# A change to a kernel

A Trainium2 kernel in Tile for eight cores. Each change is traced through the code before it is run; then its result is given, and at the end why.

## The inputs

From the reference program:

~~~python
kernel_name = 'mk_seq_postln_d1_jaxref_r4_c9e7ab'
_drawn_inputs = setup_float32
def setup_float32(seed: int=0):
    np.random.seed(seed)
    _w = jnp.asarray
    def _L0_attn_setup():
        import jax, jax.numpy as jnp
        import numpy as np
        B, T, D_MODEL, D_STATE = (8, 512, 256, 64)
        key = jax.random.key(0)
        ks = jax.random.split(key, 11)
        def lecun(k, shape):
            fan_in = shape[0]
            return jax.random.normal(k, shape, jnp.float32) / jnp.sqrt(jnp.float32(fan_in))
        return {'x': jax.random.normal(ks[0], (B, T, D_MODEL), jnp.float32), 'W_in': lecun(ks[1], (D_MODEL, D_STATE)), 'b_in': jnp.zeros((D_STATE,), jnp.float32), 'W_gate': lecun(ks[2], (D_MODEL, D_MODEL)), 'b_gate': jnp.zeros((D_MODEL,), jnp.float32), 'A': lecun(ks[3], (D_STATE, D_STATE)), 'Bm': lecun(ks[4], (D_STATE, D_STATE)), 'C': lecun(ks[5], (D_MODEL, D_STATE)), 'D': lecun(ks[6], (D_MODEL, D_STATE)), 'W_out': lecun(ks[7], (D_MODEL, D_MODEL)), 'b_out': jnp.zeros((D_MODEL,), jnp.float32)}
    _L0_attn_in = _L0_attn_setup()
    def _L0_ffn_setup():
        import jax, jax.numpy as jnp
        import numpy as np
        def _binarize(w):
            alpha = jax.lax.stop_gradient(jnp.mean(jnp.abs(w), axis=1, keepdims=True))
            bw = alpha * jnp.sign(w)
            return w + jax.lax.stop_gradient(bw - w)
        key = jax.random.key(0)
        k1, k2, k3, k4, k5 = jax.random.split(key, 5)
        D, H = (256, 1024)
        x = jax.random.normal(k1, (64, 196, D), dtype=jnp.float32)
        w1 = jax.random.normal(k2, (H, D), dtype=jnp.float32) * 0.02
        b1 = jax.random.normal(k3, (H,), dtype=jnp.float32) * 0.02
        w2 = jax.random.normal(k4, (D, H), dtype=jnp.float32) * 0.02
        b2 = jax.random.normal(k5, (D,), dtype=jnp.float32) * 0.02
        return {'x': x, 'w1': w1, 'b1': b1, 'w2': w2, 'b2': b2}
    _L0_ffn_in = _L0_ffn_setup()
    _d = {'L0_attn_x': _L0_attn_in['x'], 'L0_attn_W_in': _L0_attn_in['W_in'], 'L0_attn_b_in': _L0_attn_in['b_in'], 'L0_attn_W_gate': _L0_attn_in['W_gate'], 'L0_attn_b_gate': _L0_attn_in['b_gate'], 'L0_attn_A': _L0_attn_in['A'], 'L0_attn_Bm': _L0_attn_in['Bm'], 'L0_attn_C': _L0_attn_in['C'], 'L0_attn_D': _L0_attn_in['D'], 'L0_attn_W_out': _L0_attn_in['W_out'], 'L0_attn_b_out': _L0_attn_in['b_out'], 'L0_ffn_w1': _L0_ffn_in['w1'], 'L0_ffn_b1': _L0_ffn_in['b1'], 'L0_ffn_w2': _L0_ffn_in['w2'], 'L0_ffn_b2': _L0_ffn_in['b2']}
    _x0 = _d['L0_attn_x']
    _d['L0_attn_x'] = jax.random.normal(jax.random.fold_in(jax.random.key(0), 1), (2, 4096, 256), dtype=_x0.dtype)
    del _x0
    return _d
def setup_float32(seed=0):
    import zlib
    import numpy as np
    out = dict(_drawn_inputs(seed))
    spreads = {'L0_attn_b_in': (0.0, 0.52), 'L0_attn_b_gate': (0.0, 0.727), 'L0_attn_b_out': (0.0, 0.1)}
    factors = {'L0_ffn_b1': 8.0, 'L0_ffn_b2': 2.923}
    for name, (base, spread) in spreads.items():
        noise = np.random.default_rng([zlib.crc32(name.encode()), seed]).standard_normal(out[name].shape)
        drawn = base * np.exp(spread * noise) if base else spread * noise
        out[name] = jnp.asarray(drawn.astype(out[name].dtype))
    for name, factor in factors.items():
        out[name] = (out[name] * factor).astype(out[name].dtype)
    return out
def setup_inputs():
    return {k: jnp.asarray(v).astype(jnp.bfloat16) for k, v in setup_float32(0).items()}
~~~

## The kernel

This version passes the check below.

~~~python
import ml_dtypes
import numpy as np
import concourse.bass as bass
import concourse.tile as tile
from concourse import mybir
from concourse.libnrt import PhysicalAddress, logical_to_physical_core_id
from concourse.masks import make_identity
from concourse.replica_groups import get_dma_mask_from_physical
BF = mybir.dt.bfloat16
F16 = mybir.dt.float16
F32 = mybir.dt.float32
AF = mybir.ActivationFunctionType
OP = mybir.AluOpType
AX = mybir.AxisListType
NT = 1024
L = 8
C = 128
HC = 3
WARM = 18
HALF = 64
UC = HALF + HC
EPS = 1e-5
PAY = 0
TOL = 2.0 ** -7
BIG = 3e38
TINY = 2.0 ** -126
NDUMMY = 4
PIECES = tuple((i, i + 1) for i in range(L))
PO = (0, 1, 2, 0, 1, 3, 2, 0)
def input_shard_spec():
    return {}
def kernel(tc, ins, outs):
    nc = tc.nc
    x = ins["L0_attn_x"]
    xf = x[:, :, :].rearrange("b t d -> (b t) d")
    of = outs[0][:, :, :].rearrange("b t d -> (b t) d")
    pid = nc.sync.partition_id()
    live = np.ones(8, np.float32)
    live[[0, 4]] = 0.0
    mtab = nc.inline_tensor(np.repeat(live[:, None], 64, 1))
    hal = HC * L
    ht = np.zeros((8, hal, hal + L * UC), np.float32)
    ht[:, :, 0:hal] = live[:, None, None] * np.eye(hal)
    mr = np.ones((8, 2, L, UC), np.float32)
    mr[:, 0, :, 0:HC] = live[:, None, None]
    ht[:, 0:2, hal:] = mr.reshape(8, 2, L * UC)
    htab = nc.inline_tensor(ht.astype(ml_dtypes.bfloat16))
    ftab = nc.inline_tensor(-np.eye(8, 1, dtype=np.float32))
    with tc.sbuf_pool(name="k", bufs=1) as kp, tc.psum_pool(name="ps", bufs=1) as pp, \
            tc.sbuf_pool(name="wk", bufs=4) as wk, tc.manual_schedule():
        body(tc, nc, ins, xf, of, pid, ftab, mtab, htab, kp, pp, wk)
def body(tc, nc, ins, xf, of, pid, ftab, mtab, htab, kp, pp, wk):
    def rows(nme):
        return ins[nme][:, :].rearrange("(k p) s -> p k s", p=128)
    def sb(shape, name, dt=BF):
        return kp.tile(shape, dt, name=name)
    win = sb([128, 2, 64], "win")
    w1 = sb([128, 8, 256], "w1")
    bm = sb([64, 64], "bm")
    am = sb([64, 64], "am")
    nc.scalar.dma_start(out=win[:], in_=rows("L0_attn_W_in"))
    nc.scalar.dma_start(out=bm[:], in_=ins["L0_attn_Bm"][:, :])
    nc.scalar.dma_start(out=am[:], in_=ins["L0_attn_A"][:, :])
    hm_t = sb([HC * L, HC * L + L * UC], "hm_t")
    pid_a = nc.scalar.partition_id()
    nc.scalar.dma_start(out=hm_t[:], in_=htab[bass.ds(pid_a, 1), :, :].rearrange("o p q -> (o p) q"))
    hd = hm_t[:, 0:HC * L]
    mrow = hm_t[0:2, HC * L:].rearrange("p (j c) -> p j c", j=L)
    ident = sb([128, 128], "ident")
    make_identity(nc, ident[:])
    bsel = sb([128, 2], "bsel")
    nc.gpsimd.memset(bsel[:], 0.0)
    for hf in range(2):
        nc.gpsimd.dma_start(out=bsel[hf * 64:hf * 64 + 64, hf:hf + 1], in_=ins["L0_attn_b_in"][:].unsqueeze(1))
    mask = sb([64, 1], "mask", F32)
    xs = sb([128, L, 256], "xs")
    xh = sb([HC * L, 256], "xh")
    xsrc = xf[bass.ds(pid * NT, NT), :].rearrange("(p j) d -> p j d", p=128)
    hbase = ((pid + 7) % 8) * NT + (NT - HC * L)
    nc.sync.dma_start(out=xs[:, 6:8, :], in_=xsrc[:, 6:8, :])
    nc.sync.dma_start(out=xh[:], in_=xf[bass.ds(hbase, HC * L), :])
    nc.sync.dma_start(out=xs[:, 0:3, :], in_=xsrc[:, 0:3, :])
    nc.sync.dma_start(out=xs[:, 3:6, :], in_=xsrc[:, 3:6, :])
    wg = sb([128, 2, 256], "wg")
    cdr = sb([128, 2, 2, 64], "cdr")
    wo = sb([128, 2, 256], "wo")
    w2 = sb([128, 2, 1024], "w2")
    nc.sync.dma_start(out=mask[:], in_=mtab[bass.ds(pid, 1), :].rearrange("o p -> p o"))
    nc.sync.dma_start(out=w1[:], in_=rows("L0_ffn_w1"))
    nc.sync.dma_start(out=w2[:], in_=rows("L0_ffn_w2"))
    nc.sync.dma_start(out=wo[:], in_=rows("L0_attn_W_out"))
    first = sb([1, 1], "first", F32)
    nc.sync.dma_start(out=first[:], in_=ftab[bass.ds(pid, 1), :])
    brow = sb([10, 128], "brow")
    bb = sb([128, 512], "bb")
    nc.gpsimd.dma_start(out=brow[0:2, :], in_=ins["L0_attn_b_gate"][:].rearrange("(k p) -> k p", p=128))
    nc.gpsimd.dma_start(out=brow[2:10, :], in_=ins["L0_ffn_b1"][:].rearrange("(k p) -> k p", p=128))
    nc.gpsimd.dma_start(out=bb[:, 0:256], in_=ins["L0_attn_b_out"][:].unsqueeze(0).broadcast_to([128, 256]))
    nc.gpsimd.dma_start(out=bb[:, 256:512], in_=ins["L0_ffn_b2"][:].unsqueeze(0).broadcast_to([128, 256]))
    scr = sb([128, 512], "scr")
    nc.vector.memset(scr[:], 0.0)
    tiny = sb([128, 8], "tiny", F32)
    nc.scalar.activation(tiny[:, 0:1], scr[:, 0:1], AF.Gelu)
    nc.scalar.dma_start(out=wg[:], in_=rows("L0_attn_W_gate"))
    nc.scalar.dma_start(out=cdr[:, 0, :, :], in_=rows("L0_attn_C"))
    nc.scalar.dma_start(out=cdr[:, 1, :, :], in_=rows("L0_attn_D"))
    bd = sb([128, 2, 128], "bd")
    nc.vector.memset(bd[:], 0.0)
    wbz = sb([128, 2, 2, 128], "wbz")
    nc.vector.memset(wbz[:], 0.0)
    cdz = sb([128, 2, 2, 256], "cdz")
    winz = sb([128, 2, 2, 128], "winz")
    nc.vector.memset(winz[:], 0.0)
    ident2 = sb([128, 128], "ident2")
    nc.gpsimd.tensor_scalar(ident2[:], ident[:], 2.0, None, OP.mult)
    dd = sb([128, 16], "dd", F32)
    nc.vector.memset(dd[:], 0.0)
    swp = sb([128, 128], "swp", F16)
    nc.gpsimd.tensor_copy(swp[:, 0:64], ident[:, 64:128])
    nc.gpsimd.tensor_copy(swp[:, 64:128], ident[:, 0:64])
    mhalf = sb([128, 2], "mhalf", F32)
    nc.vector.memset(mhalf[:], -0.5)
    nc.gpsimd.memset(cdz[:], 0.0)
    warm = pp.tile([128, 512], F32, name="warm", tag="P3")
    def dummy(n):
        for _ in range(n):
            nc.tensor.matmul(warm[:], scr[:, 0:128], scr[:], start=True, stop=True)
    dummy(NDUMMY)
    winT = sb([64, 2, 128], "winT")
    pw = pp.tile([64, 2, 128], BF, name="pwin", tag="a0")
    for k in range(2):
        nc.tensor.transpose(pw[:, k, :], win[:, k, :], ident[:])
    nc.vector.tensor_copy(winT[:], pw[:])
    dummy(1)
    pwb = pp.tile([128, 2, 64], F32, name="pwb", tag="a1")
    for k in range(2):
        nc.tensor.matmul(pwb[:, k, :], winT[:, k, :], bm[:], start=(k == 0), stop=(k == 1), skip_group_check=True)
    for hf in range(2):
        nc.vector.tensor_copy(bd[hf * 64:hf * 64 + 64, 0, hf * 64:hf * 64 + 64], bm[:])
    dummy(1)
    brb = sb([2, 128], "brb")
    pbb = pp.tile([2, 128], F32, name="pbb", tag="P0")
    nc.tensor.matmul(pbb[:], bsel[:], bd[:, 0, :], start=True, stop=True)
    for hf in range(2):
        nc.vector.tensor_copy(wbz[:, hf, :, hf * 64:hf * 64 + 64], pwb[:])
    nc.vector.tensor_copy(brb[:], pbb[:])
    dummy(1)
    bi32 = sb([128, 1], "bi32", F32)
    for hf in range(2):
        nc.gpsimd.tensor_copy(bd[hf * 64:hf * 64 + 64, 1, hf * 64:hf * 64 + 64], am[:])
    for hf in range(2):
        nc.gpsimd.tensor_copy(winz[:, hf, :, hf * 64:hf * 64 + 64], win[:])
        nc.gpsimd.tensor_copy(bi32[hf * 64:hf * 64 + 64, :], bsel[hf * 64:hf * 64 + 64, hf:hf + 1])
    xT = sb([128, 2, L, C + HC], "xT")
    us = sb([128, L, UC], "us")
    hx = {}
    def xtr_pe(a, b):
        hx[a] = pp.tile([128, 2, b - a, 128], BF, name="ptx", tag={6: "a0", 0: "a1", 3: "P1"}[a])
        for k in range(2):
            for j in range(a, b):
                nc.tensor.transpose(hx[a][:, k, j - a, :], xs[:, j, k * 128:(k + 1) * 128], ident[:])
    def xtr_ev(a, b):
        nc.vector.tensor_copy(xT[:, :, a:b, HC:], hx[a][:])
    def umm(a, b, tag):
        pu = pp.tile([128, b - a, UC], F32, name="pu", tag=tag)
        for k in range(2):
            for hf in range(2):
                nc.tensor.matmul(pu[:], winz[:, hf, k, :], xT[:, k, a:b, hf * HALF:hf * HALF + UC],
                                 start=(k == 0 and hf == 0), stop=(k == 1 and hf == 1))
        nc.vector.tensor_scalar(us[:, a:b, :], pu[:], bi32[:], None, OP.add)
    def umask(a, b):
        nc.vector.tensor_scalar(us[0:64, a:b, 0:HC], us[0:64, a:b, 0:HC], mask[0:64, :], None, OP.mult)
    hw = [sb([128, L, HALF], f"h{q}", F16) for q in range(HC + 1)]
    hm = hw[HC]
    pvs = [None] * (HC + 1)
    pvb = None
    START = HC * L - WARM
    def PV(q, a):
        return pvb if q == 1 and a >= 3 else pvs[q]
    def vdir(q, a, b, first, tag=None):
        nonlocal pvb
        if first:
            tl = pp.tile([128, L, HALF], F32, name="pv", tag=tag or f"v{q % 2}")
            if tag:
                pvb = tl
            else:
                pvs[q] = tl
        o = PV(q, a)[:, a:b, :]
        for k in range(2):
            for hf in range(2):
                c0 = hf * HALF + q
                nc.tensor.matmul(o, wbz[:, hf, k, :], xT[:, k, a:b, c0:c0 + HALF], start=(first and k == 0 and hf == 0), stop=False, skip_group_check=True)
        nc.tensor.matmul(o, brb[:], mrow[:, a:b, q:q + HALF], start=False, stop=False, skip_group_check=True)
    def vmm(q, a, b, first):
        if first:
            pvs[q] = pp.tile([128, L, HALF], F32, name="pv", tag=f"v{q % 2}")
        nc.tensor.matmul(pvs[q][:, a:b, :], bd[:, 0, :], us[:, a:b, q:q + HALF], start=first, stop=False, skip_group_check=True)
    def step(s):
        q, j = s // L, s % L
        if s > START:
            prev = hw[(s - 1) // L][:, (s - 1) % L, :]
            nc.tensor.matmul(PV(q, j)[:, j, :], bd[:, 1, :], prev, start=False, stop=(j == L - 1), skip_group_check=True)
        nc.scalar.activation(hw[q][:, j, :], PV(q, j)[:, j, :], AF.Tanh)
    b32 = sb([128, 10], "b32", F32)
    cd = sb([128, 2, 2, 2, 64], "cd")
    woh = sb([128, 2, 256], "woh")
    tg = sb([128, 2, L, C], "tg")
    qx = sb([128, 2, L, C], "qx")
    x2b = sb([128, L, 256], "x2b")
    sw1T = sb([128, 2, 1024], "sw1T")
    bw2T = sb([128, 8, 256], "bw2T")
    junk = sb([128, 256], "junk")
    s1 = sb([128, 8, 256], "s1")
    s2 = sb([128, 2, 1024], "s2")
    a1 = sb([128, 8], "a1", F32)
    a2 = sb([128, 2, 4], "a2", F32)
    a2s = sb([128, 2], "a2s", F32)
    bbh = sb([128, 256], "bbh")
    Ps = [None] * 4
    def kw(tag):
        d = pp.tile([128, 512], F32, name="kw", tag=tag)
        nc.tensor.matmul(d[:], scr[:, 0:128], scr[:], start=True, stop=True)
    def f_bias():
        pbt = pp.tile([128, 10], BF, name="pbt", tag="a0")
        nc.tensor.transpose(pbt[:], brow[:], ident[0:10, 0:10])
        nc.vector.tensor_scalar(b32[:, 0:2], pbt[:, 0:2], 0.5, None, OP.mult)
        nc.vector.tensor_copy(b32[:, 2:10], pbt[:, 2:10])
    def f_cdup():
        for dup in range(2):
            nc.gpsimd.tensor_copy(cd[:, :, :, dup, :], cdr[:])
    def f_cd():
        pc = pp.tile([128, 2, 256], BF, name="pc", tag="a1")
        for i in range(2):
            for m in range(2):
                nc.tensor.transpose(pc[:, i, m * 128:m * 128 + 128], cd[:, i, m, :, :].rearrange("p a s -> p (a s)"), ident[:])
        for hf in range(2):
            nc.vector.tensor_copy(cdz[hf * 64:hf * 64 + 64, :, hf, :], pc[hf * 64:hf * 64 + 64, :, :])
    gt = {}
    def f_gate(g, m, k, tag):
        gs = slice(g * 4, g * 4 + 4)
        if k == 0:
            gt[g, m] = pp.tile([128, 4, C], F32, name="pg", tag=tag)
        nc.tensor.matmul(gt[g, m][:], wg[:, k, m * 128:m * 128 + 128], xT[:, k, gs, HC:], start=(k == 0), stop=(k == 1))
    def f_gact(g, m, h):
        js = slice(g * 4 + h * 2, g * 4 + h * 2 + 2)
        nc.scalar.activation(tg[:, m, js, :], gt[g, m][:, h * 2:h * 2 + 2, :], AF.Tanh, bias=b32[:, m:m + 1], scale=0.5)
    tm = sb([128, 2, L, C], "tm")
    def f_qx(g, m):
        gs = slice(g * 4, g * 4 + 4)
        nc.vector.tensor_scalar(tm[:, m, gs, :], tg[:, m, gs, :], -1.0, 1.0, OP.mult, OP.add)
        nc.gpsimd.tensor_tensor(qx[:, m, gs, :], tm[:, m, gs, :], xT[:, m, gs, HC:], OP.mult)
    def f_x2b(j):
        nc.gpsimd.tensor_tensor(x2b[:, j, :], xs[:, j, :], bbh[:], OP.add)
    def f_woh():
        nc.gpsimd.tensor_scalar(woh[:], wo[:], 0.5, None, OP.mult)
    def f_P(p):
        Ps[p] = pp.tile([128, 2, 2, 128], F32, name="P", tag=f"P{p}")
        for m in range(2):
            for hf in range(2):
                nc.tensor.matmul(Ps[p][:, m, :, hf * 64:hf * 64 + 64], cdz[:, 1, hf, m * 128:m * 128 + 128],
                                 us[:, 2 * p:2 * p + 2, HC:], start=(m == 0 and hf == 0), stop=False, skip_group_check=True)
    def f_sgn1():
        nc.vector.tensor_scalar(s1[:], w1[:], -TINY, TINY, OP.max, OP.min)
    def f_sgn2():
        nc.vector.tensor_scalar(s2[:], w2[:], BIG, 1.0, OP.mult, OP.min)
    def f_abs1s(t):
        nc.scalar.activation(junk[:], w1[:, t, :], AF.Abs, scale=1.0 / 256, accum_out=a1[:, t:t + 1])
    def f_abs2(k, t):
        nc.scalar.activation(junk[:], w2[:, k, t * 256:t * 256 + 256], AF.Abs, scale=1.0 / 1024, accum_out=a2[:, k, t:t + 1])
    def f_abs2v(t):
        nc.vector.tensor_reduce(a2[:, 1, t:t + 1], w2[:, 1, t * 256:t * 256 + 256], AX.X, OP.add, apply_absolute_value=True)
    def f_a2(k):
        nc.vector.tensor_reduce(a2s[:, k:k + 1], a2[:, k, :], AX.X, OP.add)
        if k == 1:
            nc.vector.tensor_scalar(a2s[:, 1:2], a2s[:, 1:2], 1.0 / 1024, None, OP.mult)
    def f_scale2(k):
        nc.vector.tensor_scalar(s2[:, k, :], s2[:, k, :], -1.0, a2s[:, k:k + 1], OP.max, OP.mult)
    w1p = {}
    def f_w1T(k, hh, tag):
        pw = pp.tile([128, 4, 128], BF, name="pw", tag=tag)
        for t in range(4):
            nc.tensor.transpose(pw[:, t, :], s1[:, hh * 4 + t, k * 128:k * 128 + 128], ident[:])
        w1p[k, hh] = pw
    def f_w1e(k, hh):
        nc.vector.tensor_scalar(sw1T[:, k, hh * 512:hh * 512 + 512].rearrange("p (t f) -> p t f", t=4), w1p[k, hh][:],
                                1.0 / TINY, None, OP.mult)
    def f_w2T(k, hh, tag):
        pw = pp.tile([128, 4, 128], BF, name="pw", tag=tag)
        for t in range(4):
            nc.tensor.transpose(pw[:, t, :], s2[:, k, (hh * 4 + t) * 128:(hh * 4 + t) * 128 + 128], ident[:])
        w1p[2 + k, hh] = pw
    def f_w2e(k, hh):
        nc.vector.tensor_copy(bw2T[:, hh * 4:hh * 4 + 4, k * 128:k * 128 + 128], w1p[2 + k, hh][:])
    def f_bb():
        nc.gpsimd.tensor_scalar(bbh[:], bb[:, 0:256], 0.5, None, OP.mult)
    fill = {s: [] for s in range(START, (HC + 1) * L)}
    def at(s, f, *a):
        fill[START + s].append(lambda: f(*a))
    for t, s in enumerate((4, 5, 6, 7, 8)):
        at(s, f_abs1s, t)
    gl = [(0, 0, 7), (0, 1, 9), (1, 0, 11), (1, 1, 14)]
    for i, (g, m, s) in enumerate(gl):
        for k in range(2):
            at(s + k, f_gate, g, m, k, ("P1", "P2")[i % 2])
            at(s + 2 + k, f_gact, g, m, k)
    at(1, vdir, 1, 0, 3, True)
    at(1, f_sgn1)
    at(2, vdir, 1, 3, 6, True, "P3")
    at(2, f_cdup)
    at(3, vdir, 1, 6, 8, False)
    at(3, f_bb)
    at(3, f_bias)
    at(4, umm, 3, 6, "P0")
    at(5, umm, 6, 8, "P2")
    at(6, umm, 0, 3, "P0")
    at(6, umask, 0, 8)
    at(8, f_cd)
    at(8, f_sgn2)
    at(9, vmm, 2, 0, 8, True)
    at(10, f_w1T, 0, 0, "a0")
    at(10, f_w1e, 0, 0)
    for j in range(4):
        at(11 + j, f_abs2v, j)
    at(12, f_w1T, 1, 0, "a1")
    at(11, f_qx, 0, 0)
    at(12, f_w1e, 1, 0)
    at(13, f_P, 0)
    at(13, f_qx, 0, 1)
    at(13, vmm, 3, 0, 8, True)
    at(14, f_w1T, 0, 1, "a0")
    at(14, f_w1e, 0, 1)
    at(15, f_abs2, 0, 0)
    at(14, f_a2, 1)
    at(15, f_P, 3)
    at(15, f_woh)
    at(15, f_scale2, 1)
    at(15, f_qx, 1, 0)
    at(16, f_P, 1)
    at(17, f_w1T, 1, 1, "a1")
    at(17, f_w1e, 1, 1)
    for j in range(4):
        at((3, 4, 5, 6)[j], f_x2b, j)
    x1 = sb([128, L, 256], "x1")
    x1b = sb([128, L, 256], "x1b")
    x1T = sb([128, 2, L, 128], "x1T")
    evs = [sb([128, 8, (b - a) * 256 + (4 if a == PAY else 0)], f"ev{a}") for a, b in PIECES]
    T = {"n": 0}
    def stats(srcs):
        n = len(srcs)
        st = wk.tile([128, 2, 6], F32, name="st")
        mv = wk.tile([128, 2, 2], F32, name="mv")
        rs = wk.tile([128, 2], F32, name="rs")
        for i in range(n):
            nc.vector.bn_stats(st[:, i, :], srcs[i])
        for i in range(n):
            nc.vector.bn_aggr(mv[:, i, :], st[:, i, :])
        nc.vector.tensor_scalar(rs[:, 0:n], mv[:, 0:n, 1], EPS, None, OP.add)
        nc.gpsimd.tensor_tensor(rs[:, 0:n], rs[:, 0:n], mhalf[:, 0:n], OP.pow)
        return mv, rs
    def negb(mv, rs, n):
        nb = wk.tile([128, 2], F32, name="nb")
        nc.vector.scalar_tensor_tensor(nb[:, 0:n], mv[:, 0:n, 0], -1.0, rs[:, 0:n], OP.mult, OP.mult)
        return nb
    def norms(dsts, srcs, mv, rs, eng, nb=None):
        n = len(srcs)
        if eng is nc.scalar and nb is None:
            nb = negb(mv, rs, n)
        for i in range(n):
            if eng is nc.vector:
                nc.vector.tensor_scalar(dsts[i], srcs[i], mv[:, i, 0:1], rs[:, i:i + 1], OP.subtract, OP.mult)
            else:
                nc.scalar.activation(dsts[i], srcs[i], AF.Identity, bias=nb[:, i:i + 1], scale=rs[:, i:i + 1])
    def S1(p):
        j = 2 * p
        for m in range(2):
            for hf in range(2):
                nc.tensor.matmul(Ps[p][:, m, :, hf * 64:hf * 64 + 64], cdz[:, 0, hf, m * 128:m * 128 + 128],
                                 hm[:, j:j + 2, :], start=False, stop=(m == 1 and hf == 1), skip_group_check=True)
    def E1(p):
        e = wk.tile([128, 2, 2, 128], BF, name="e")
        nc.vector.scalar_tensor_tensor(e[:], tg[:, :, 2 * p:2 * p + 2, :], 1.0, Ps[p][:], OP.add, OP.mult)
        T["e", p] = e
    def E2(p, eng=None):
        (eng or nc.vector).tensor_tensor(T["e", p][:], T["e", p][:], qx[:, :, 2 * p:2 * p + 2, :], OP.add)
    r0 = {}
    def S1t(i):
        for m in range(2):
            for hf in range(2):
                nc.tensor.matmul(Ps[0][:, m, i, hf * 64:hf * 64 + 64], cdz[:, 0, hf, m * 128:m * 128 + 128],
                                 hm[:, i, :], start=False, stop=(i == 1 and m == 1 and hf == 1), skip_group_check=True)
    def E1t(i):
        if i == 0:
            T["e", 0] = wk.tile([128, 2, 2, 128], BF, name="e")
        nc.vector.scalar_tensor_tensor(T["e", 0][:, :, i, :], tg[:, :, i, :], 1.0, Ps[0][:, :, i, :], OP.add, OP.mult)
    def S2x(i):
        if i == 0:
            r0[0] = pp.tile([128, 2, 256], F32, name="r0", tag="v0")
        nc.tensor.matmul(PR(i), ident2[:], x2b[:, i, :], start=(i == 0), stop=False, skip_group_check=True)
        for k in range(2):
            nc.tensor.matmul(PR(i), qx[:, k, i, :], woh[:, k, :], start=False, stop=False, skip_group_check=True)
    def S2e(i):
        for k in range(2):
            nc.tensor.matmul(PR(i), T["e", 0][:, k, i, :], woh[:, k, :], start=False, stop=(i == 1 and k == 1), skip_group_check=True)
    def PR(j):
        if j < 2:
            return r0[0][:, j, :]
        return Ps[j // 2][:, j % 2, :, :].rearrange("p a b -> p (a b)")
    def S2r(p, i):
        pr = PR(2 * p + i)
        nc.tensor.matmul(pr, ident2[:], x2b[:, 2 * p + i, :], start=(i == 0), stop=False, skip_group_check=True)
        for k in range(2):
            nc.tensor.matmul(pr, T["e", p][:, k, i, :], woh[:, k, :], start=False, stop=(i == 1 and k == 1), skip_group_check=True)
    def S2s(p):
        T["s1", p] = stats([PR(2 * p), PR(2 * p + 1)])
    def S2(p):
        S2r(p, 0)
        S2r(p, 1)
        S2s(p)
    def S3(p, eng, nb=None):
        norms([x1[:, 2 * p, :], x1[:, 2 * p + 1, :]], [PR(2 * p), PR(2 * p + 1)], *T["s1", p], eng, nb)
    def S3b(j):
        nc.gpsimd.tensor_tensor(x1b[:, j, :], x1[:, j, :], bb[:, 256:512], OP.add)
    def S4(p, ev, tag="v0"):
        px = pp.tile([128, 2, 2, 128], BF, name="px", tag=tag)
        for i in range(2):
            for k in range(2):
                nc.tensor.transpose(px[:, k, i, :], x1[:, 2 * p + i, k * 128:k * 128 + 128], ident[:])
        ev(x1T[:, :, 2 * p:2 * p + 2, :], px[:])
    def S4t(j, ev, tag):
        px = pp.tile([128, 2, 128], BF, name="px", tag=tag)
        for k in range(2):
            nc.tensor.transpose(px[:, k, :], x1[:, j, k * 128:k * 128 + 128], ident[:])
        ev(x1T[:, :, j, :], px[:])
    def F1(i, t):
        a, b = PIECES[i]
        if t == 0:
            T["ge", i] = wk.tile([128, 8, 2, 128], BF, name="ge", bufs=3)
        ph = pp.tile([128, b - a, 128], F32, name="ph", tag=("a0", "a1", "v1")[T["n"] % 3])
        T["n"] += 1
        for k in range(2):
            nc.tensor.matmul(ph[:], sw1T[:, k, t * 128:t * 128 + 128], x1T[:, k, a:b, :], start=(k == 0), stop=(k == 1))
        nc.scalar.activation(T["ge", i][:, t, 0:b - a, :], ph[:], AF.Gelu, bias=b32[:, 2 + t:3 + t], scale=a1[:, t:t + 1])
    def F2(i, t):
        a, b = PIECES[i]
        if t == 0:
            T["po", i] = pp.tile([128, 2, 256], F32, name="po", tag=f"P{PO[i]}")
            for j in range(a, b):
                nc.tensor.matmul(T["po", i][:, j - a, :], ident[:], x1b[:, j, :], start=(j == a), stop=False, skip_group_check=True)
        for j in range(a, b):
            nc.tensor.matmul(T["po", i][:, j - a, :], T["ge", i][:, t, j - a, :], bw2T[:, t, :],
                             start=False, stop=(t == 7), skip_group_check=True)
    def F3s(i):
        a, b = PIECES[i]
        T["s2", i] = stats([T["po", i][:, j - a, :] for j in range(a, b)])
    def F3(i, eng=None):
        a, b = PIECES[i]
        src = [T["po", i][:, j - a, :] for j in range(a, b)]
        norms([evs[i][:, 0, k * 256:k * 256 + 256] for k in range(b - a)], src, *T["s2", i], eng or nc.vector)
    root0 = pid == 0
    def send(cc, i):
        a, b = PIECES[i]
        ev = evs[i]
        for arm in tc.SwitchCoreId([mybir.EngineType.Pool], n=128):
            r = arm.logical % 8
            def phys(rank):
                return logical_to_physical_core_id(arm.logical - r + rank, arm.node_id_4)
            root = phys(0)
            pa = PhysicalAddress.from_phys(root)
            if r == 0:
                cc.wait_entry_barrier(synchronizes=[ev[:]])
                tot = sum(bin(get_dma_mask_from_physical(phys(s), root)).count("1") for s in range(1, 8))
                cc.wait_inc(cc.sems[i], tot, acquire=[ev[:]])
            else:
                cc.remote_dma(ev[:, r, :], ev[:, 0, :], remote_sem=cc.sems[i], pid=pa.pnc, routing_id=pa.rid,
                              dma_engine_mask=get_dma_mask_from_physical(int(arm) % 128, root))
        dst = of.rearrange("(s p j) d -> p s (j d)", s=8, p=128)[:, :, a * 256:b * 256]
        nc.sync.dma_start(out=dst, in_=ev[:, :, 0:(b - a) * 256], cond=root0)
    pay = evs[[a for a, b in PIECES].index(PAY)][:, :, -4:].bitcast(F16)
    nc.gpsimd.memset(pay, 0.0)
    gap = sb([128, HALF - 1], "gap", F16)
    sw = sb([128, 8], "sw", F16)
    dm = sb([128, 1], "dm", BF)
    flag = sb([1, 1], "flag", F32)
    flagi = sb([1, 1], "flagi", mybir.dt.int32)
    def boundary():
        nc.gpsimd.tensor_tensor(gap[:], hw[HC - 1][:, L - 1, 1:HALF], hm[:, L - 1, 0:HALF - 1], OP.subtract)
        nc.gpsimd.tensor_copy(pay[:, 0, 1:2], hm[:, L - 1, HALF - 1:HALF])
        nc.gpsimd.tensor_copy(pay[:, 0, 2:3], hw[HC - 1][:, L - 1, 0:1])
    def boundary_max():
        nc.vector.tensor_reduce(pay[:, 0, 0:1], gap[:], AX.X, OP.max, apply_absolute_value=True)
    def verdict_a():
        psw = pp.tile([128, 8], F32, name="psw", tag="v0")
        nc.tensor.matmul(psw[:], swp[:], pay[:, :, 2], start=True, stop=True)
        nc.vector.tensor_copy(dd[:, 0:8], pay[:, :, 0])
        nc.vector.tensor_tensor(dd[0:64, 8:16], pay[0:64, :, 1], psw[0:64, :], OP.subtract)
        for a, b in ((0, 3), (4, 7)):
            nc.vector.tensor_tensor(dd[64:128, 8 + a:8 + b], pay[64:128, a:b, 1], psw[64:128, a + 1:b + 1], OP.subtract)
        nc.vector.tensor_reduce(dm[:], dd[:], AX.X, OP.max, apply_absolute_value=True)
    def verdict_b():
        pdm = pp.tile([1, 128], BF, name="pdm", tag="v0")
        nc.tensor.transpose(pdm[:], dm[:], ident[:])
        nc.vector.tensor_reduce(flag[:], pdm[:], AX.X, OP.max)
        nc.vector.tensor_scalar(flag[:], flag[:], TOL, None, OP.is_le)
        nc.vector.tensor_scalar(flag[:], flag[:], -1.0, first[:], OP.add, OP.mult)
        nc.vector.tensor_copy(flagi[:], flag[:])
    def exact():
        xq = sb([128, 2, 256], "xq")
        xqT = sb([128, 2, 2, 128], "xqT")
        uq = sb([128, 128], "uq")
        hq = sb([128, 129], "hq", F16)
        tq = sb([128, 2, 128], "tq")
        eq = sb([128, 2, 128], "eq")
        mq = sb([128, 2, 128], "mq")
        xb = sb([128, 256], "xb")
        y1 = sb([128, 256], "y1")
        y1T = sb([128, 2, 128], "y1T")
        gq = sb([128, 8, 128], "gq")
        yo = sb([128, 2, 256], "yo")
        sq = sb([128, 6], "sq", F32)
        vq = sb([128, 2], "vq", F32)
        rq = sb([128, 1], "rq", F32)
        def ln(dst, src):
            nc.vector.bn_stats(sq[:], src)
            nc.vector.bn_aggr(vq[:], sq[:])
            nc.vector.tensor_scalar(rq[:], vq[:, 1:2], EPS, None, OP.add)
            nc.gpsimd.tensor_tensor(rq[:], rq[:], mhalf[:, 0:1], OP.pow)
            nc.vector.tensor_scalar(dst, src, vq[:, 0:1], rq[:], OP.subtract, OP.mult)
        nc.vector.memset(hq[:], 0.0)
        with tc.For_i(0, 4096, 128) as i:
            for hf in range(2):
                nc.sync.dma_start(out=xq[:, hf, :], in_=xf[bass.ds(i + hf * 4096, 128), :])
            px = pp.tile([128, 2, 2, 128], BF, name="qpx", tag="a0")
            for k in range(2):
                for hf in range(2):
                    nc.tensor.transpose(px[:, k, hf, :], xq[:, hf, k * 128:k * 128 + 128], ident[:])
            nc.vector.tensor_copy(xqT[:], px[:])
            pu = pp.tile([128, 128], F32, name="qpu", tag="a1")
            for k in range(2):
                for hf in range(2):
                    nc.tensor.matmul(pu[:], winz[:, hf, k, :], xqT[:, k, hf, :],
                                     start=(k == 0 and hf == 0), stop=(k == 1 and hf == 1))
            nc.vector.tensor_scalar(uq[:], pu[:], bi32[:], None, OP.add)
            pv = pp.tile([128, 128], F32, name="qpv", tag="v0")
            nc.tensor.matmul(pv[:], bd[:, 0, :], uq[:], start=True, stop=False, skip_group_check=True)
            for t in range(128):
                nc.tensor.matmul(pv[:, t:t + 1], bd[:, 1, :], hq[:, t:t + 1], start=False, stop=(t == 127), skip_group_check=True)
                nc.scalar.activation(hq[:, t + 1:t + 2], pv[:, t:t + 1], AF.Tanh)
            for hf in range(2):
                pg = pp.tile([128, 2, 128], F32, name="qpg", tag="P0")
                pd = pp.tile([128, 2, 128], F32, name="qpd", tag="P1")
                for m in range(2):
                    ms = slice(m * 128, m * 128 + 128)
                    for k in range(2):
                        nc.tensor.matmul(pg[:, m, :], wg[:, k, ms], xqT[:, k, hf, :], start=(k == 0), stop=(k == 1))
                    nc.scalar.activation(tq[:, m, :], pg[:, m, :], AF.Tanh, bias=b32[:, m:m + 1], scale=0.5)
                    nc.tensor.matmul(pd[:, m, :], cdz[:, 1, hf, ms], uq[:], start=True, stop=False)
                    nc.tensor.matmul(pd[:, m, :], cdz[:, 0, hf, ms], hq[:, 1:129], start=False, stop=True)
                nc.vector.scalar_tensor_tensor(eq[:], tq[:], 1.0, pd[:], OP.add, OP.mult)
                nc.vector.scalar_tensor_tensor(mq[:], tq[:], -1.0, xqT[:, :, hf, :], OP.add, OP.mult)
                nc.vector.tensor_tensor(eq[:], eq[:], mq[:], OP.subtract)
                nc.vector.tensor_tensor(xb[:], xq[:, hf, :], bbh[:], OP.add)
                pr = pp.tile([128, 256], F32, name="qpr", tag="P2")
                nc.tensor.matmul(pr[:], ident2[:], xb[:], start=True, stop=False)
                for k in range(2):
                    nc.tensor.matmul(pr[:], eq[:, k, :], woh[:, k, :], start=False, stop=(k == 1))
                ln(y1[:], pr[:])
                py = pp.tile([128, 2, 128], BF, name="qpy", tag="a0")
                for k in range(2):
                    nc.tensor.transpose(py[:, k, :], y1[:, k * 128:k * 128 + 128], ident[:])
                nc.vector.tensor_copy(y1T[:], py[:])
                for t in range(8):
                    ph = pp.tile([128, 128], F32, name="qph", tag=("v1", "P3")[t % 2])
                    for k in range(2):
                        nc.tensor.matmul(ph[:], sw1T[:, k, t * 128:t * 128 + 128], y1T[:, k, :], start=(k == 0), stop=(k == 1))
                    nc.scalar.activation(gq[:, t, :], ph[:], AF.Gelu, bias=b32[:, 2 + t:3 + t], scale=a1[:, t:t + 1])
                nc.vector.tensor_tensor(xb[:], y1[:], bb[:, 256:512], OP.add)
                po = pp.tile([128, 256], F32, name="qpo", tag="P2")
                nc.tensor.matmul(po[:], ident[:], xb[:], start=True, stop=False)
                for t in range(8):
                    nc.tensor.matmul(po[:], gq[:, t, :], bw2T[:, t, :], start=False, stop=(t == 7))
                ln(yo[:, hf, :], po[:])
                nc.sync.dma_start(out=of[bass.ds(i + hf * 4096, 128), :], in_=yo[:, hf, :])
            nc.vector.tensor_copy(hq[:, 0:1], hq[:, 128:129])
    xtr_pe(6, 8)
    xtr_ev(6, 8)
    phx = pp.tile([128, 2, HC * L], BF, name="phx", tag="P2")
    for k in range(2):
        nc.tensor.transpose(phx[:, k, :], xh[:, k * 128:(k + 1) * 128], hd)
    nc.vector.tensor_copy(xT[:, :, :, 0:HC], phx[:].rearrange("p k (c j) -> p k j c", j=L))
    xtr_pe(0, 3)
    xtr_ev(0, 3)
    vdir(0, 6, 8, True)
    xtr_pe(3, 6)
    xtr_ev(3, 6)
    for s in range(START, HC * L):
        step(s)
        for f in fill[s]:
            f()
    NP = len(PIECES)
    with tc.collective(replica_groups=[list(range(8))], shared_outs=[e[:] for e in evs], sems=NP) as cc:
        ffn = [[("F1", 0, t)] for t in range(8)]
        for i in range(1, NP + 1):
            for t in range(8):
                ffn.append(([("F1", i, t)] if i < NP else []) + [("F2", i - 1, t)])
        ffn.append([])
        for i in range(NP):
            end = 8 * (i + 2) - 1
            ffn[end].append(("F3s", i))
            late = end + 3 if i < NP - 2 else end
            ffn[late] += [("F3", i), ("S", i)]
        def run(n):
            for _ in range(n):
                for it in ffn.pop(0) if ffn else ():
                    if it[0] == "F1":
                        F1(*it[1:])
                    elif it[0] == "F2":
                        F2(*it[1:])
                    elif it[0] == "F3s":
                        F3s(it[1])
                    elif it[0] == "F3":
                        F3(it[1], nc.scalar if it[1] == NP - 2 else nc.vector)
                    else:
                        send(cc, it[1])
        base = HC * L
        AC, VC = nc.scalar.copy, nc.vector.tensor_copy
        step(base)
        f_abs2(0, 1)
        f_P(2)
        f_qx(1, 1)
        step(base + 1)
        f_abs2(0, 2)
        S1t(0)
        E1t(0)
        S2x(0)
        step(base + 2)
        f_abs2(0, 3)
        S1t(1)
        E1t(1)
        f_w2T(1, 0, "a0")
        f_w2e(1, 0)
        step(base + 3)
        f_abs1s(5)
        S2e(0)
        s0 = stats([PR(0)])
        S2x(1)
        step(base + 4)
        f_abs1s(6)
        S2e(1)
        s1_ = stats([PR(1)])
        f_w2T(1, 1, "a1")
        f_a2(0)
        f_scale2(0)
        norms([x1[:, 0, :]], [PR(0)], *s0, nc.vector)
        f_w2e(1, 1)
        S1(1)
        step(base + 5)
        f_abs1s(7)
        norms([x1[:, 1, :]], [PR(1)], *s1_, nc.vector)
        f_w2T(0, 0, "a0")
        step(base + 6)
        f_w2T(0, 1, "a1")
        E1(1)
        S1(2)
        step(base + 7)
        S4t(0, AC, "P0")
        f_w2e(0, 0)
        f_w2e(0, 1)
        E2(1)
        S4t(1, AC, "P0")
        S3b(0)
        for j in range(4, 8):
            f_x2b(j)
        boundary()
        S1(3)
        run(2)
        S2r(1, 0)
        S2r(1, 1)
        S2s(1)
        run(6)
        S3b(1)
        E1(2)
        E2(2, nc.gpsimd)
        run(1)
        S3(1, nc.vector)
        boundary_max()
        E1(3)
        run(2)
        S4(1, VC)
        run(4)
        S3b(2)
        S3b(3)
        E2(3, nc.gpsimd)
        S2r(2, 0)
        S2r(2, 1)
        S2s(2)
        run(4)
        S3(2, nc.vector)
        S3b(4)
        S3b(5)
        run(4)
        S2r(3, 0)
        S2r(3, 1)
        S2s(3)
        run(2)
        S4(2, VC)
        run(4)
        S3(3, nc.vector)
        run(4)
        S3b(6)
        S3b(7)
        run(4)
        S4(3, VC)
        while len(ffn) > 14:
            run(1)
        verdict_a()
        while ffn:
            run(1)
        verdict_b()
    with tc.If(nc.values_load(flagi[:], min_val=0, max_val=1) != 0):
        exact()
~~~

## The check

Each version is built for the chip and then run in the instruction-level simulator with its race detector on. The run must end, and the outputs must be finite and agree with the reference within bounds. A version can fail by a data race, a semaphore race, a deadlock, NaN or inf, wrong values, a read of memory that it has not written, or a refusal by the build. The simulator fills memory that was never written with NaN and refuses most reads of bytes that still belong to an earlier tile. Tile gives a tile its slot at its first write; tiles of one tag take their slots in the order in which the code first writes them, while other ready work may be reordered; a deadlock over slots is found when the kernel is built. The race detector takes semaphore waits and drains, with what follows from them, as order. Queue order serves between TensorE's matmuls and transposes, except in the row-tile case below; on another engine it does not order a compute instruction's write after an earlier compute instruction's read, whatever the distance. It also counts as data races, when nothing orders them, two engines on one PSUM bank and 32-partition quadrant, reads included; two matmuls from different row tiles of one tiling mode into one bank and quadrant; and two Pool instructions in which different Q7 cores both read or both write the same 16 partitions, the cores being counted from each operand's start partition. A wait on an engine's compute instruction covers its earlier compute instructions. Most reads of SBUF or PSUM bytes last written under another tensor's name are refused, padding included.

## Change 1, to the kernel above

~~~diff
--- before.py
+++ after.py
@@ -23,7 +23,6 @@
 PAY = 0
 TOL = 2.0 ** -7
 BIG = 3e38
-TINY = 2.0 ** -126
 NDUMMY = 4
 PIECES = tuple((i, i + 1) for i in range(L))
 PO = (0, 1, 2, 0, 1, 3, 2, 0)
@@ -252,17 +251,18 @@
     def f_x2b(j):
         nc.gpsimd.tensor_tensor(x2b[:, j, :], xs[:, j, :], bbh[:], OP.add)
     def f_woh():
-        nc.gpsimd.tensor_scalar(woh[:], wo[:], 0.5, None, OP.mult)
+        nc.vector.tensor_scalar(woh[:], wo[:], 0.5, None, OP.mult)
     def f_P(p):
         Ps[p] = pp.tile([128, 2, 2, 128], F32, name="P", tag=f"P{p}")
         for m in range(2):
             for hf in range(2):
                 nc.tensor.matmul(Ps[p][:, m, :, hf * 64:hf * 64 + 64], cdz[:, 1, hf, m * 128:m * 128 + 128],
                                  us[:, 2 * p:2 * p + 2, HC:], start=(m == 0 and hf == 0), stop=False, skip_group_check=True)
-    def f_sgn1():
-        nc.vector.tensor_scalar(s1[:], w1[:], -TINY, TINY, OP.max, OP.min)
-    def f_sgn2():
-        nc.vector.tensor_scalar(s2[:], w2[:], BIG, 1.0, OP.mult, OP.min)
+    def f_sgn(dst, src):
+        nc.vector.tensor_scalar(dst, src, BIG, 1.0, OP.mult, OP.min)
+    def f_scale1(a, b):
+        for t in range(a, b):
+            nc.vector.tensor_scalar(s1[:, t, :], s1[:, t, :], -1.0, a1[:, t:t + 1], OP.max, OP.mult)
     def f_abs1s(t):
         nc.scalar.activation(junk[:], w1[:, t, :], AF.Abs, scale=1.0 / 256, accum_out=a1[:, t:t + 1])
     def f_abs2(k, t):
@@ -282,8 +282,7 @@
             nc.tensor.transpose(pw[:, t, :], s1[:, hh * 4 + t, k * 128:k * 128 + 128], ident[:])
         w1p[k, hh] = pw
     def f_w1e(k, hh):
-        nc.vector.tensor_scalar(sw1T[:, k, hh * 512:hh * 512 + 512].rearrange("p (t f) -> p t f", t=4), w1p[k, hh][:],
-                                1.0 / TINY, None, OP.mult)
+        nc.vector.tensor_copy(sw1T[:, k, hh * 512:hh * 512 + 512].rearrange("p (t f) -> p t f", t=4), w1p[k, hh][:])
     def f_w2T(k, hh, tag):
         pw = pp.tile([128, 4, 128], BF, name="pw", tag=tag)
         for t in range(4):
@@ -292,19 +291,21 @@
     def f_w2e(k, hh):
         nc.vector.tensor_copy(bw2T[:, hh * 4:hh * 4 + 4, k * 128:k * 128 + 128], w1p[2 + k, hh][:])
     def f_bb():
-        nc.gpsimd.tensor_scalar(bbh[:], bb[:, 0:256], 0.5, None, OP.mult)
+        nc.vector.tensor_scalar(bbh[:], bb[:, 0:256], 0.5, None, OP.mult)
     fill = {s: [] for s in range(START, (HC + 1) * L)}
     def at(s, f, *a):
         fill[START + s].append(lambda: f(*a))
-    for t, s in enumerate((4, 5, 6, 7, 8)):
+    for t, s in enumerate((4, 5, 6, 7, 8, 13, 14, 15)):
         at(s, f_abs1s, t)
-    gl = [(0, 0, 7), (0, 1, 9), (1, 0, 11), (1, 1, 14)]
-    for i, (g, m, s) in enumerate(gl):
+    gl = [(0, 0, 7, 9), (0, 1, 9, 11), (1, 0, 12, 16)]
+    for i, (g, m, s, z) in enumerate(gl):
         for k in range(2):
             at(s + k, f_gate, g, m, k, ("P1", "P2")[i % 2])
-            at(s + 2 + k, f_gact, g, m, k)
+            at(z + k, f_gact, g, m, k)
+    for k in range(2):
+        at(14 + k, f_gate, 1, 1, k, "P2")
     at(1, vdir, 1, 0, 3, True)
-    at(1, f_sgn1)
+    at(1, f_sgn, s1[:], w1[:])
     at(2, vdir, 1, 3, 6, True, "P3")
     at(2, f_cdup)
     at(3, vdir, 1, 6, 8, False)
@@ -315,29 +316,27 @@
     at(6, umm, 0, 3, "P0")
     at(6, umask, 0, 8)
     at(8, f_cd)
-    at(8, f_sgn2)
+    at(8, f_scale1, 0, 4)
     at(9, vmm, 2, 0, 8, True)
     at(10, f_w1T, 0, 0, "a0")
     at(10, f_w1e, 0, 0)
+    at(10, f_sgn, s2[:], w2[:])
     for j in range(4):
         at(11 + j, f_abs2v, j)
-    at(12, f_w1T, 1, 0, "a1")
+    at(11, f_w1T, 1, 0, "a1")
     at(11, f_qx, 0, 0)
-    at(12, f_w1e, 1, 0)
+    at(11, f_w1e, 1, 0)
     at(13, f_P, 0)
     at(13, f_qx, 0, 1)
     at(13, vmm, 3, 0, 8, True)
-    at(14, f_w1T, 0, 1, "a0")
-    at(14, f_w1e, 0, 1)
-    at(15, f_abs2, 0, 0)
     at(14, f_a2, 1)
-    at(15, f_P, 3)
     at(15, f_woh)
+    at(15, f_scale1, 4, 8)
     at(15, f_scale2, 1)
-    at(15, f_qx, 1, 0)
-    at(16, f_P, 1)
-    at(17, f_w1T, 1, 1, "a1")
-    at(17, f_w1e, 1, 1)
+    at(16, f_P, 3)
+    at(17, f_qx, 1, 0)
+    at(17, f_w1T, 0, 1, "a0")
+    at(17, f_w1e, 0, 1)
     for j in range(4):
         at((3, 4, 5, 6)[j], f_x2b, j)
     x1 = sb([128, L, 256], "x1")
@@ -393,17 +392,16 @@
             T["e", 0] = wk.tile([128, 2, 2, 128], BF, name="e")
         nc.vector.scalar_tensor_tensor(T["e", 0][:, :, i, :], tg[:, :, i, :], 1.0, Ps[0][:, :, i, :], OP.add, OP.mult)
     def S2x(i):
-        if i == 0:
-            r0[0] = pp.tile([128, 2, 256], F32, name="r0", tag="v0")
-        nc.tensor.matmul(PR(i), ident2[:], x2b[:, i, :], start=(i == 0), stop=False, skip_group_check=True)
-        for k in range(2):
-            nc.tensor.matmul(PR(i), qx[:, k, i, :], woh[:, k, :], start=False, stop=False, skip_group_check=True)
+        r0[i] = pp.tile([128, 256], F32, name="r0", tag=("v0", "P0")[i])
+        nc.tensor.matmul(PR(i), ident2[:], x2b[:, i, :], start=True, stop=False)
+        for k in range(2):
+            nc.tensor.matmul(PR(i), qx[:, k, i, :], woh[:, k, :], start=False, stop=False)
     def S2e(i):
         for k in range(2):
-            nc.tensor.matmul(PR(i), T["e", 0][:, k, i, :], woh[:, k, :], start=False, stop=(i == 1 and k == 1), skip_group_check=True)
+            nc.tensor.matmul(PR(i), T["e", 0][:, k, i, :], woh[:, k, :], start=False, stop=(k == 1))
     def PR(j):
         if j < 2:
-            return r0[0][:, j, :]
+            return r0[j][:]
         return Ps[j // 2][:, j % 2, :, :].rearrange("p a b -> p (a b)")
     def S2r(p, i):
         pr = PR(2 * p + i)
@@ -439,7 +437,7 @@
         T["n"] += 1
         for k in range(2):
             nc.tensor.matmul(ph[:], sw1T[:, k, t * 128:t * 128 + 128], x1T[:, k, a:b, :], start=(k == 0), stop=(k == 1))
-        nc.scalar.activation(T["ge", i][:, t, 0:b - a, :], ph[:], AF.Gelu, bias=b32[:, 2 + t:3 + t], scale=a1[:, t:t + 1])
+        nc.scalar.activation(T["ge", i][:, t, 0:b - a, :], ph[:], AF.Gelu, bias=b32[:, 2 + t:3 + t])
     def F2(i, t):
         a, b = PIECES[i]
         if t == 0:
@@ -572,7 +570,7 @@
                     ph = pp.tile([128, 128], F32, name="qph", tag=("v1", "P3")[t % 2])
                     for k in range(2):
                         nc.tensor.matmul(ph[:], sw1T[:, k, t * 128:t * 128 + 128], y1T[:, k, :], start=(k == 0), stop=(k == 1))
-                    nc.scalar.activation(gq[:, t, :], ph[:], AF.Gelu, bias=b32[:, 2 + t:3 + t], scale=a1[:, t:t + 1])
+                    nc.scalar.activation(gq[:, t, :], ph[:], AF.Gelu, bias=b32[:, 2 + t:3 + t])
                 nc.vector.tensor_tensor(xb[:], y1[:], bb[:, 256:512], OP.add)
                 po = pp.tile([128, 256], F32, name="qpo", tag="P2")
                 nc.tensor.matmul(po[:], ident[:], xb[:], start=True, stop=False)
@@ -624,59 +622,64 @@
         base = HC * L
         AC, VC = nc.scalar.copy, nc.vector.tensor_copy
         step(base)
-        f_abs2(0, 1)
-        f_P(2)
-        f_qx(1, 1)
+        f_gact(1, 1, 0)
+        f_P(1)
         step(base + 1)
-        f_abs2(0, 2)
+        f_gact(1, 1, 1)
         S1t(0)
         E1t(0)
         S2x(0)
         step(base + 2)
-        f_abs2(0, 3)
+        f_abs2(0, 0)
         S1t(1)
         E1t(1)
-        f_w2T(1, 0, "a0")
-        f_w2e(1, 0)
+        f_w1T(1, 1, "a1")
         step(base + 3)
-        f_abs1s(5)
+        f_abs2(0, 1)
+        f_P(2)
         S2e(0)
         s0 = stats([PR(0)])
+        f_w1e(1, 1)
+        step(base + 4)
+        f_abs2(0, 2)
         S2x(1)
-        step(base + 4)
-        f_abs1s(6)
         S2e(1)
         s1_ = stats([PR(1)])
+        f_w2T(1, 0, "a0")
+        step(base + 5)
+        f_abs2(0, 3)
+        norms([x1[:, 0, :]], [PR(0)], *s0, nc.vector)
+        S1(1)
         f_w2T(1, 1, "a1")
+        step(base + 6)
+        f_w2e(1, 0)
+        norms([x1[:, 1, :]], [PR(1)], *s1_, nc.vector)
+        f_w2e(1, 1)
+        f_qx(1, 1)
+        S1(2)
+        step(base + 7)
+        S4t(0, AC, "v0")
         f_a2(0)
         f_scale2(0)
-        norms([x1[:, 0, :]], [PR(0)], *s0, nc.vector)
-        f_w2e(1, 1)
-        S1(1)
-        step(base + 5)
-        f_abs1s(7)
-        norms([x1[:, 1, :]], [PR(1)], *s1_, nc.vector)
-        f_w2T(0, 0, "a0")
-        step(base + 6)
-        f_w2T(0, 1, "a1")
+        S4t(1, AC, "P0")
         E1(1)
-        S1(2)
-        step(base + 7)
-        S4t(0, AC, "P0")
-        f_w2e(0, 0)
-        f_w2e(0, 1)
         E2(1)
-        S4t(1, AC, "P0")
         S3b(0)
         for j in range(4, 8):
             f_x2b(j)
         boundary()
         S1(3)
         run(2)
+        f_w2T(0, 0, "v0")
+        f_w2e(0, 0)
+        run(2)
+        f_w2T(0, 1, "v0")
+        f_w2e(0, 1)
         S2r(1, 0)
         S2r(1, 1)
         S2s(1)
-        run(6)
+        run(2)
+        run(2)
         S3b(1)
         E1(2)
         E2(2, nc.gpsimd)
~~~

### Trace

**1. The hunks, in order.**
- `TINY` is deleted.
- `f_woh` and `f_bb` move from Pool to VectorE (`woh`, `bbh`).
- `f_sgn1`/`f_sgn2` become `f_sgn`; new `f_scale1` rewrites `s1` in place with `a1`.
- `f_w1e` becomes a plain copy into `sw1T`.
- Fill table: `f_abs1s` 5–7 move to 13–15; gate reads move; `f_scale1` enters at 8 and 15; the w1 transposes, `f_P(3)` and `f_qx(1,0)` shift; `f_P(1)` and `f_abs2(0,0)` leave.
- `S2x`/`S2e`/`PR`: one `r0` tile becomes two, [128,256] F32, tags v0 and P0.
- Both Gelu calls (`F1`, `exact`) lose `scale=a1`.
- The tail from `step(base)` is rearranged: tags a0, a1, v0, P0, P1, P2.

**2. Names.** `TINY` was used only in `f_sgn1` and `f_w1e`, both rewritten. No call to `f_sgn1` or `f_sgn2` remains. `f_gact`, `f_P` and `f_qx` are defined before the tail. `START` is 24-18 = 6, so `at(17, ...)` is step 23, the last trip of the fill loop. The largest new entry is 16+1 = 17, so no queued function is lost.

**3. Is the sign arithmetic still right, and finite?** `tensor_scalar(dst, src, BIG, 1.0, OP.mult, OP.min)` gives +1 for positive weights and a large negative for negative ones. w1 is 0.02 times a normal draw, so about 0.1 times 3e38 is 3e37, finite in bf16. `f_scale1` then takes max with -1 and multiplies by `a1[:, t:t+1]`, giving ±a1 in bf16. Row t*128+p of w1 is `s1[p, t, :]`, and `a1[p, t]` is its own mean. After the transpose that row is column t*128+p of `sw1T`, hence Gelu's output partition p in block t, where the old `scale` acted. Both Gelu calls drop it, so it is applied once in either path. The bias lies outside the scale, as before. Rounding a1 to bf16 costs under 0.4 %, as w2's path already does.

**4. Is each `a1` column written before `f_scale1` reads it?** `f_abs1s` 0..3 run at 4..7 and `f_scale1(0,4)` at 8. Columns 4..7 come at 8, 13, 14, 15; `f_scale1(4,8)` is at 15. In entry 15 the abs loop registers first, so column 7 precedes its reader. ScalarE writes and VectorE reads: a tracked RAW dependency. `f_w1T(0,0)` and `(1,0)` read s1 blocks 0..3 at 10 and 11. `(0,1)` reads blocks 4..7 at 17, and `(1,1)` after step base+2. The in-place rewrite precedes every transpose.

**5. w2.** `f_sgn(s2)` is at 10. `f_abs2v` runs at 11..14, and `f_a2(1)` at 14 was registered after the fourth of them; `f_scale2(1)` is at 15. For k=0, `f_abs2(0, 0..3)` follow base+2..base+5, then `f_a2(0)` and `f_scale2(0)` come at base+7. `f_w2T(0, ...)` come after the first and second `run(2)`. When is `bw2T` first read? `ffn` entries 0..7 hold only `F1(0,t)`; entry 8 holds `F2(0,0)`. The four `run(2)` cover entries 0..7, and both `f_w2e(0, ...)` precede entry 4. Complete in time.

**6. Gates.** (0,0): P1, matmuls 7, 8, reads 9, 10. (0,1): P2, 9, 10, then 11, 12. (1,0): P1, 12, 13, then 16, 17. (1,1): P2, 14, 15, then after base and base+1. `f_qx(0,0)` at 11, `(0,1)` at 13, `(1,0)` at 17 (after the gact of that entry, registered earlier) and `(1,1)` at base+6 all follow their `tg` writes. The first reader of group 1's qx is `E2(2)`, later still.

**7. Is any tile used after its tag has passed on?** That could be a deadlock.
- P1: gate (1,0) is last read at 17; `f_P(1)` after base.
- P2: gate (1,1) last read after base+1; `f_P(2)` after base+3; `S1(2)` at base+6.
- P3: `pvb` serves q=1, j≥3, steps 11..15; `f_P(3)` is at step 22.
- a0: w1T(0,0) at 10, w1T(0,1) at 17 with its copy there, w2T(1,0) at base+4, copied at base+6; F1 starts later.
- a1: pc at 8, w1T(1,0) at 11, w1T(1,1) at base+2 copied at base+3, w2T(1,1) at base+5 copied at base+6.
- v0: pvs[2] ends at step 23; `r0[0]` from base+1 to its norm at base+5; S4t(0) at base+7; then the two w2T tiles, each evacuated before the next; then `S4(1)`.

Every reuse follows the last access of the previous tile in program order.

**8. P0, the new tenant.** `Ps[0]` is written from 13 and by `S1t(0)`, `S1t(1)`; its last read is `E1t(1)` after base+2. `r0[1]` is first written by `S2x(1)` after base+4. Its norm is at base+6, `S4t(1, AC, "P0")` at base+7, and `F2(0)` takes P0 at entry 8. PR(0) and PR(1) no longer resolve to `Ps[0]`. The VectorE-to-TensorE handover in this bank needs a wait, which the slot release supplies.

**9. Accumulation groups in r0.** Each tile has its own bank. `ident2 @ x2b` covers all 256 columns with `start=True`, and `S2e` stops at k=1. The PSUM page of the Trainium skill says a first matmul clears written-bits of the whole bank in the quadrants written; with i=0 and i=1 in separate banks neither clears the other's sum. Readers `stats([PR(0)])` and `stats([PR(1)])` follow their stops. Matmuls on other banks in between leave the bits alone.

**10. hm and statistics.** `S1t(0)`, `S1t(1)`, `S1(1)`, `S1(2)`, `S1(3)` come after base+1, +2, +5, +6, +7, and read hm columns ≤1, 2–3, 4–5, 6–7, each already produced. `s0` and `s1_` are the first two to use the four buffers, so neither waits for one.

**11. Engine moves.** `woh` and `bbh` are plain bf16 SBUF `tensor_scalar`, legal on VectorE. `bbh` is written at 3 and first read by Pool's `f_x2b(0)`, registered later in the same entry. `woh` is written at 15, first read by `S2x(0)`. The waits the removed Pool instructions carried (bb and wo DMAs) go with them to VectorE; Pool's own read of `bb[:, 256:512]` in `S3b` gets its own tracked dependency. No new SBUF tile appears, and r0's two tiles use existing banks.

**12. Weighing.** Values, tile lifetimes and first writes all close. The riskiest new access is `S2x(1)` writing P0 over the former `Ps[0]`; it is closed by `E1t(1)`, the last reader, standing two steps earlier. The remaining doubt is the unseen scheduler code behind `manual_schedule`. The forecast is a pass.

Verdict before the run: it passes the check (chance of passing: 88 in 100).

### Result

The version passed the check.

## Why change 1 passed

A near version read memory that it had not written, or went out of bounds:

~~~text
concourse.bass_interp.WorkerFailure: Worker process crashed during simulation: 1 (exit code 1), 2 (exit code 1), 3 (exit code 1), 4 (exit code 1), 5 (exit code 1), 6 (exit code 1), 7 (exit code 1), 8 (exit code 1)
Worker 1 raised RuntimeError: Attempt to read data for sbuf tensor tg_217 (id: 45) accessed memory that's partially uninitialized
(The other workers' errors are in this exception's `raised`, and on stderr.)
~~~

From that version to this one:

~~~diff
--- before.py
+++ after.py
@@ -335,5 +335,5 @@
     at(15, f_scale2, 1)
     at(16, f_P, 3)
-    at(16, f_qx, 1, 0)
+    at(17, f_qx, 1, 0)
     at(17, f_w1T, 0, 1, "a0")
     at(17, f_w1e, 0, 1)
~~~

The easiest place to break was the pairing of gate reads with `f_qx`. `f_gact(g, m, h)` writes only two of a group's four `j` entries, while `f_qx(g, m)` reads all four through `gs = slice(g * 4, g * 4 + 4)`.

The change's row `(1, 0, 12, 16)` in `gl` makes `at(z + k, f_gact, g, m, k)` write `tg[:, 0, 4:6, :]` at entry 16 and `tg[:, 0, 6:8, :]` at entry 17. The near version ran `at(16, f_qx, 1, 0)`: its VectorE `tensor_scalar` read `tg[:, 0, 4:8, :]` when only half existed, before the code that writes the rest. A tracked dependency cannot make a read wait for a write that comes later in the program. The message says the same: `tg_217` was "partially uninitialized". It does not name the instruction, but the two versions differ in this one line.

With `at(17, f_qx, 1, 0)`, entry 17 holds both calls. The `gl` loop registers first, so the second `f_gact` precedes the reader. In the kernel before the change the reads fell at 13 and 14 and `f_qx(1, 0)` at 15.

The deciding rule, from the code and the check's statement, is that for most reads every byte read must be written earlier in program order.

The trace in hindsight. The forecast was right. Step 6 decided it: it put the (1,0) reads at 16 and 17 and `f_qx` at 17 "after the gact of that entry, registered earlier". One clause is false without affecting the verdict: step 8 says `PR(0)` and `PR(1)` "no longer resolve to `Ps[0]`", but before the change they already resolved to `r0[0][:, j, :]`, in a tile of tag v0. Step 12 named `S2x(1)` on P0 as the riskiest access, and step 8 closes it with `E1t(1)` after base+2 against `S2x(1)` after base+4. The pass settles step 12's doubt about the unseen scheduler for this build and simulation only; a chip run is not run.

To carry over. When calls in a hand-written fill table are moved, expand each loop into entry numbers and check that a consumer of a whole slice stands after the last partial write, with registration order deciding inside one entry.
